# A change to a kernel

A Trainium2 kernel in raw Bass. Each change is traced through the code before it is run; then its result is given, and at the end why.

## The inputs

The reference program's inputs, by name, type and shape:

~~~text
x: float32 [8, 512, 512]
ctx_1024: float32 [8, 512, 512]
g_xattn: float32 [1]
g_ffn: float32 [1]
L0_xattn_Wq: float32 [512, 512]
L0_xattn_bq: float32 [512]
L0_xattn_Wk: float32 [512, 512]
L0_xattn_bk: float32 [512]
L0_xattn_Wv: float32 [512, 512]
L0_xattn_bv: float32 [512]
L0_xattn_Wo: float32 [512, 512]
L0_xattn_bo: float32 [512]
L0_xattn_w1: float32 [64, 3]
L0_xattn_b1: float32 [64]
L0_xattn_w2: float32 [64, 64]
L0_xattn_b2: float32 [64]
L0_xattn_w3: float32 [1, 64]
L0_xattn_b3: float32 [1]
L0_ffn_w1: float32 [2048, 512]
L0_ffn_w2: float32 [512, 2048]
~~~

## The kernel

This version passes the check below. Parts that the changes do not touch are left out, as marked.

~~~python
import math
from contextlib import ExitStack
import concourse.bass as bass
from concourse import mybir
F32 = mybir.dt.float32
F16 = mybir.dt.float16
F8 = mybir.dt.float8e4
ALU = mybir.AluOpType
ACT = mybir.ActivationFunctionType
AX = mybir.AxisListType
P = 128
B, S, D = 8, 512, 512
H, DK = 16, 32
HID = 2048
DH = 64
T = S // P
C = D // P
KC = HID // P
NB = HID // S
G4 = P // DK
EPS = 1e-5
WSCALE = 64.0
QSCALE = 1.0 / math.sqrt(DK)
LOG_T_MIN, LOG_T_MAX = math.log(0.1), math.log(10.0)
SHIFT = 3 * DK
# ... lines 26 to 34 stand in the diff
    def __init__(self, step, first):
        self.step, self.first = step, first
    def __add__(self, n):
        return Turn(self.step, self.first + n)
    def __sub__(self, n):
        return Turn(self.step, self.first - n)
# ... lines 41 to 48 left out
    def wait_ge(self, semaphore, value):
        if not isinstance(value, Turn):
            self.eng.wait_ge(semaphore, value)
            return
        if value.step not in self.fresh:
            if value.step not in self.multiples:
                self.multiples[value.step] = self.eng.alloc_register(f"turn_times_{value.step}")
            self.eng.reg_mul(self.multiples[value.step], self.turn, value.step)
            self.fresh.add(value.step)
        self.eng.reg_add(self.value, self.multiples[value.step], value.first)
        self.eng.wait_ge(semaphore, self.value)
# ... lines 60 to 62 left out
def bank_uses(has_s, has_p, has_b, has_a):
    def some(stage, count, present=True):
        return [(stage, k) for k in range(count)] if present else []
    uses = some("S", 2, has_s) + some("K", C, has_p) + some("V", T, has_p) + some("W", T, has_b)
    uses += some("X", T, has_p) + some("Q", C, has_p) + some("xq", T, has_b)
    if has_b:
        uses += some("up0", NB)
    uses += some("M", 2, has_a)
    if has_b:
        uses += some("up1", NB)
    if has_a:
        uses += [("M", 2)]
# ... lines 75 to 86 stand in the diff
        8: bank_uses(False, False, True, False)}
USES_ALL = len(USES[1])
STARTS = {-1: 0, 0: len(USES[-1]), 1: len(USES[-1]) + len(USES[0])}
STARTS[7] = STARTS[1] + 6 * USES_ALL
STARTS[8] = STARTS[7] + len(USES[7])
def mm_use(i, stage, k=0):
    if isinstance(i, int) and not 1 <= i <= 6:
        n = STARTS[i] + USES[i][stage, k]
        return n % 2, n // 2
    n = STARTS[1] + USES[1][stage, k]
    return n % 2, (i - 1) * (USES_ALL // 2) + n // 2
def nth(b, per, k):
    return (b + 1) * per + k
class Chain:
    def __init__(self, waits, sem, per, b):
        self.waits, self.sem, self.per, self.base, self.n = waits, sem, per, nth(b, per, 0), 0
    def link(self, instruction):
        instruction.then_inc(self.sem, 1)
        self.n += 1
        self.waits.wait_ge(self.sem, self.base + self.n)
# ... lines 107 to 122 left out
def flamingo_kernel(nc, x, ctxT, g_xattn, g_ffn, WqT, bq, WkT, bk, WvT, bv, WoT, bo,
                    w1T, b1, w2T, b2, w3T, b3, f1T, f2T, out):
    with ExitStack() as ctx:
# ... lines 126 to 131 left out
        vbuf = [sb(f"vbuf{p}", [P, T, D]) for p in range(2)]
# ... lines 133 to 135 left out
        f2 = sb("f2", [P, KC, D], F8)
        region1 = sb("region1", [P, 2, T * S])
        probs = region1[:, :, :].rearrange("p s (g q) -> p s g q", g=G4)
        wstage = region1
        stage_q = region1[:, 0, :].bitcast(F16).rearrange("p (l g n) -> p l g n", l=2, g=C)
        xin = region1[:, 1, :].rearrange("p (t n) -> p t n", t=T)
        xq = region1[:, 1, :].rearrange("p (t n) -> p t n", t=T)
        hq = region1[:, 1, :]
        region2 = sb("region2", [P, 6, S])
# ... lines 145 to 151 stand in the diff
        x_hl = region3[:, :, :].bitcast(F16).rearrange("p s (l n) -> p s l n", l=2)
        xqT = region3[:, :, :].bitcast(F16).rearrange("p s (c n) -> p (s c) n", c=2)
        region4 = sb("region4", [P, T * S])
        xT = region4[:, :].bitcast(F16).rearrange("p (l c n) -> p l c n", l=2, c=C)
        yT = xT
# ... lines 157 to 167 left out
        ones32 = sb("ones32", [P, P])
        bv_row = sb("bv_row", [P, D])
# ... lines 170 to 200 left out
        mrow = sb("mrow", [H * T, P], F16)
# ... lines 202 to 209 left out
        out_scale = sb("out_scale", [P, T])
        def bank(name):
            return ctx.enter_context(nc.psum_tensor(name, [P, S], F32))
        a_ps = [bank(f"a_ps{n}") for n in range(2)]
# ... lines 214 to 219 stand in the diff
        f_in, c_in = ([sem(f"{name}{n}") for n in range(2)] for name in ("f_in", "c_in"))
        x_in, res_in = sem("x_in"), sem("res_in")
        qst_in, kst_in, mrow_in = sem("qst_in"), sem("kst_in"), sem("mrow_in")
        out_done = sem("out_done")
# ... lines 224 to 226 left out
        mm_full = [sem(f"mm_full{n}") for n in range(2)]
        mm_free = [sem(f"mm_free{n}") for n in range(2)]
        per = {}
        def per_batch(name, events):
            s = sem(name)
            per[name] = (s, events)
            return s
# ... lines 234 to 240 left out
        o_norm = per_batch("o_norm", C)
# ... lines 242 to 244 left out
        norm_link = per_batch("norm_link", LINKS_NORM)
        res_ready = per_batch("res_ready", 1)
        mv2_done = per_batch("mv2_done", 1)
        var2_eps = per_batch("var2_eps", 1)
        rstd2_done = per_batch("rstd2_done", 1)
# ... lines 250 to 255 stand in the diff
        x_hi_done = per_batch("x_hi_done", T)
        x_lo_done = per_batch("x_lo_done", T)
        c_half = per_batch("c_half", C)
        c_done = per_batch("c_done", C)
        qk_hi_done = per_batch("qk_hi_done", 2 * C)
# ... lines 261 to 263 left out
        logt_done = per_batch("logt_done", 1)
        expt_done = per_batch("expt_done", 1)
        inv2t_done = per_batch("inv2t_done", 1)
        f_link = per_batch("f_link", LINKS_F)
        hq_done = per_batch("hq_done", T)
# ... lines 269 to 276 stand in the diff
            sp_waits = Waits(sp, stood)
            def at(b):
                return b if isinstance(b, int) else sp_waits.turn * b.step + b.first
            def load_x(b):
                if isinstance(b, int) and b == 1:
                    sp_waits.wait_ge(f_tern, 8)
                elif not (isinstance(b, int) and b == 0):
                    sp_waits.wait_ge(set_used, nth(b - 2, SETS, SETS))
# ... lines 285 to 292 left out
            def stack(b, par):
                for stage, dst, s_in, first in ((stage_k, kst[par], kst_in, 0), (stage_q, qst[par], qst_in, C)):
                    sp_waits.wait_ge(qk_lo_done, nth(b, 2 * C, first + C))
                    for slot, part in enumerate((0, 0, 1) if first == 0 else (0, 1, 0)):
                        for g in range(G4):
                            sp.dma_start(dst[slot * DK:(slot + 1) * DK, g * C:(g + 1) * C, :],
                                         stage[g * DK:(g + 1) * DK, part, :, :]).then_inc(s_in, 16)
            def body(i, par):
                has_a, has_b, has_p = stages(i)
# ... lines 302 to 369 left out
        SMALL_LOADS = 12 * 16
        @block.gpsimd
        def _(pool):
            pool_waits = Waits(pool, stood)
# ... lines 374 to 400 left out
            def inverse_deviation(b, mv, mv_done, with_eps, rstd, done):
# ... lines 402 to 404 left out
                pool_waits.wait_ge(with_eps, nth(b, 1, 1))
                pool.tensor_tensor(rstd[:, :], rstd[:, :], neg_half[:, :], ALU.pow).then_inc(done, 1)
            def body(i, par):
                has_a, has_b, has_p = stages(i)
                if isinstance(i, int) and i == 0:
                    pool_waits.wait_ge(setup_dve, SETUP_STEPS)
                if has_b:
                    pool_waits.wait_ge(res_in, i * 16)
                    for t in range(T):
                        ins = pool.tensor_tensor(xres[:, t, :], xres[:, t, :], bo_row[:, :], ALU.add)
                    ins.then_inc(res_ready, 1)
# ... lines 416 to 422 left out
                def split_qk(n):
                    pool_waits.wait_ge(qk_hi_done, nth(i + 1, 2 * C, n + 1))
                    stage = stage_k if n < C else stage_q
                    pool.tensor_tensor(stage[:, 1, n % C, :], qk32[:, n % 2, :], stage[:, 0, n % C, :],
                                       ALU.subtract).then_inc(qk_lo_done, 1)
                def split_x(t):
                    pool_waits.wait_ge(x_hi_done, nth(i + 1, T, t + 1))
                    pool.tensor_tensor(x_hl[:, t % 2, 1, :], xin[:, t, :], x_hl[:, t % 2, 0, :], ALU.subtract) \
                        .then_inc(x_lo_done, 1)
# ... lines 432 to 437 stand in the diff
                if has_b:
                    inverse_deviation(i - 1, mv2, mv2_done, var2_eps, rstd2, rstd2_done)
                if has_p:
                    split_x(2)
                    split_x(3)
                    for n in range(C, 2 * C):
                        split_qk(n)
            iterations(pool, pool_waits, body)
        @block.scalar
        def _(act):
            act_waits = Waits(act, stood)
            def weight_hi(n, name):
                act_waits.wait_ge(w_in[name], 16)
                nc.scalar.activation(w_hi[name][:, :, :].rearrange("p c n -> p (c n)"), w_from[name],
                                     ACT.Copy, scale=WSCALE).then_inc(w_hi_done, 1)
            weight_hi(0, "k")
            weight_hi(1, "v")
            act_waits.wait_ge(small_in, SMALL_LOADS)
# ... lines 456 to 458 left out
            def first_exp(b, k):
                n, t = k // T, k % T
                act_waits.wait_ge(a_max, nth(b, H * T, k + 1))
                act_waits.wait_ge(a_stat, nth(b, H * T, k - 1))
                nc.scalar.activation(etile[:, k % 2, :], a_ps[k % 2][:, :], ACT.Exp,
                                     bias=nmax[:, slot_of(n), t:t + 1], scale=1.0).then_inc(a_exp, 1)
            def second_exp(b, s, g):
                slot = slot_of(G4 * (s // T) + g)
                act_waits.wait_ge(b_full, nth(b, H * T, G4 * s + g + 1))
                if s == 0 and g == 0:
                    act_waits.wait_ge(inv2t_done, nth(b, 1, 1))
                if g == 0:
                    act_waits.wait_ge(set_used, nth(b, SETS, s - 1))
                nc.scalar.activation(probs[:, s % 2, g, :], b_ps[g % 2][:, :], ACT.Exp,
                                     scale=inv2t[:, slot:slot + 1]).then_inc(b_exp, 1)
            def body(i, par):
# ... lines 475 to 482 stand in the diff
                        act_waits.wait_ge(f_in[s % 2], 16 * (s // 2 + 1))
                        nc.scalar.activation(wstage[:, s % 2, :], wstage[:, s % 2, :], ACT.Abs,
                                             accum_out=wabs[:, s // 4, s % 4:s % 4 + 1]).then_inc(f_abs, 1)
                def tiles_a(point):
                    for k in dense_tiles(point) if has_a else ():
                        first_exp(i, k)
                def qk_out(n, stage):
                    kq = 1 if n < C else 0
                    bank_n, before = mm_use(i, stage, n % C)
                    act_waits.wait_ge(mm_full[bank_n], before + 1)
                    if n >= 2:
                        act_waits.wait_ge(qk_lo_done, nth(i + 1, 2 * C, n - 1))
                    nc.scalar.activation(qk32[:, n % 2, :], mm_ps[bank_n][:, :], ACT.Identity,
                                         bias=bqk[:, kq, n % C:n % C + 1],
                                         scale=(1.0 if kq else QSCALE) / WSCALE,
                                         accum_out=qksum[1 - par][:, kq * C + n % C:kq * C + n % C + 1]) \
                        .then_inc(mm_free[bank_n], 1)
                if isinstance(i, int) and i == -1:
                    act_waits.wait_ge(bqk_in, 32)
                for n in range(C):
# ... lines 503 to 510 stand in the diff
                    tiles_a(C + 2 * T + n)
                    if has_p:
                        qk_out(C + n, "Q")
                def mlp(n, hid):
                    bank_n, before = mm_use(i, "M", n + 1)
                    act_waits.wait_ge(mm_full[bank_n], before + 1)
                    nc.scalar.activation(hid[:, :], mm_ps[bank_n][0:DH, 0:H], ACT.Gelu,
                                         bias=b12[:, n:n + 1]).then_inc(mm_free[bank_n], 1)
                def gelus(t):
                    if t >= 2:
                        act_waits.wait_ge(hq_done, nth(i - 1, T, t - 1))
                    if t == 1 and has_p:
                        act_waits.wait_ge(qst_in, (i + 2) * 16 * 3 * G4)
                    for n in range(NB):
                        bank_n, before = mm_use(i, f"up{t}", n)
                        act_waits.wait_ge(mm_full[bank_n], before + 1)
                        nc.scalar.activation(hbuf[t % 2][:, n * S:(n + 1) * S], mm_ps[bank_n][:, :],
                                             ACT.Gelu, scale=xmax[:, 3, t:t + 1]).then_inc(mm_free[bank_n], 1)
# ... lines 529 to 541 stand in the diff
                if has_a:
                    mlp(1, hid2)
                if has_b:
                    for t in range(T):
# ... lines 546 to 548 left out
                if has_a:
                    act_waits.wait_ge(logt_done, nth(i, 1, 1))
                    nc.scalar.activation(expt[:, :], logt[:, :], ACT.Exp, scale=-1.0).then_inc(expt_done, 1)
            iterations(act, act_waits, body)
        @block.vector
        def _(dve):
# ... lines 555 to 557 left out
            for g in range(G4):
                vec.memset(qmask[g * DK:(g + 1) * DK, g:g + 1], 1.0).then_inc(setup_dve, 1)
            for p in range(2):
                vec.memset(kst[p][SHIFT:SHIFT + 1, :, :], 1.0).then_inc(setup_dve, 1)
            def weight_lo(n, name):
                dve_waits.wait_ge(w_hi_done, n + 1)
                vec.scalar_tensor_tensor(out=w_lo[name][:, :, :].rearrange("p c n -> p (c n)"),
                                         in0=w_from[name], scalar=WSCALE,
                                         in1=w_hi[name][:, :, :].rearrange("p c n -> p (c n)"),
                                         op0=ALU.mult, op1=ALU.subtract).then_inc(w_lo_done, 1)
# ... lines 568 to 570 left out
            dve_waits.wait_ge(small_in, SMALL_LOADS)
            vec.tensor_scalar(bqk[:, 0, :], bqk[:, 0, :], QSCALE, None, ALU.mult).then_inc(setup_dve, 1)
            for f, factor in enumerate((1.0 / (S * S), -1.0 / S, 1.0 / (S * (S - 1.0) * (S / 2) ** 2))):
                vec.tensor_scalar(w1r[:, f, :], w1r[:, f, :], factor, None, ALU.mult).then_inc(setup_dve, 1)
            vec.tensor_scalar(w3s[:, :], ones32[0:DH, :], w3c[:, 0:1], None, ALU.mult).then_inc(setup_dve, 1)
            dve_waits.wait_ge(setup_tanh, 1)
            vec.tensor_scalar(bo_row[:, :], bo_row[:, :], tg[:, 0:1], None, ALU.mult).then_inc(setup_dve, 1)
            vec.tensor_scalar(tg_w[:, :], tg[:, 0:1], 1.0 / WSCALE, None, ALU.mult).then_inc(setup_dve, 1)
            vec.tensor_scalar(tg[:, 1:2], tg[:, 1:2], 1.0 / 127.0, None, ALU.mult).then_inc(setup_dve, 1)
            weight_lo(2, "q")
            weight_lo(3, "o")
            def row_max(b, k):
                dve_waits.wait_ge(a_full, nth(b, H * T, k + 1))
                vec.tensor_reduce(nmax[:, slot_of(k // T), k % T:k % T + 1], a_ps[k % 2][:, :], AX.X, ALU.max,
                                  negate=True).then_inc(a_max, 1)
            def row_stat(b, k):
                dve_waits.wait_ge(a_exp, nth(b, H * T, k + 1))
                vec.bn_stats(stat[:, slot_of(k // T) * T + k % T, :], etile[:, k % 2, :]).then_inc(a_stat, 1)
            def tile_a(b, k):
                row_max(b, k)
                if k > 0:
                    row_stat(b, k - 1)
            def normalise(b, G):
                c = Chain(dve_waits, norm_link, LINKS_NORM, b)
# ... lines 595 to 608 stand in the diff
                dve_waits.wait_ge(a_stat, nth(b, H * T, H * T))
                total, diff, square, inv = (mstep[:, k, :] for k in range(4))
                c.link(vec.tensor_tensor(total, stat[:, :, 1], stat[:, :, 4], ALU.add))
                c.link(vec.tensor_tensor(diff, stat[:, :, 1], stat[:, :, 4], ALU.subtract))
                c.link(vec.tensor_tensor(diff, diff, diff, ALU.mult))
# ... lines 614 to 627 left out
            def residual(i, t):
# ... lines 629 to 631 left out
                dve_waits.wait_ge(mm_full[bank_n], before + 1)
                vec.scalar_tensor_tensor(out=xres[:, t, :], in0=mm_ps[bank_n][:, :], scalar=tg_w[:, 0:1],
                                         in1=xres[:, t, :], op0=ALU.mult, op1=ALU.add) \
                    .then_inc(mm_free[bank_n], 1)
# ... lines 636 to 639 left out
            def norm_residual(b, c, has_p):
# ... lines 641 to 644 left out
                for t in range(T):
                    ins = vec.tensor_scalar(xq[:, t, :], xres[:, t, :], mv2[:, t, 0:1], rstd2[:, t:t + 1],
                                            ALU.subtract, ALU.mult)
                c.link(ins)
            def quantise_x(b, c):
# ... lines 650 to 653 left out
                for t in range(T):
                    vec.tensor_scalar(xq[:, t, :], xq[:, t, :], xmax[:, 2, t:t + 1], MAGIC,
                                      ALU.mult, ALU.add).then_inc(xq_done, 1)
                c.end()
            def norm_x(i, t, has_b):
                b = i + 1
                if t == 0 and has_b:
                    dve_waits.wait_ge(y_done, nth(i - 1, C, C))
                if t >= 2:
                    bank_n, before = mm_use(i, "X", t - 2)
                    dve_waits.wait_ge(mm_full[bank_n], before + 1)
                vec.tensor_scalar(x_hl[:, t % 2, 0, :], xin[:, t, :], mv1[:, t, 0:1], rstd1[:, t:t + 1],
# ... lines 666 to 676 stand in the diff
                    ins = vec.bn_stats(st6[:, t, :], xin[:, t, :])
                ins.then_inc(p_link, 1)
                dve_waits.wait_ge(p_link, nth(b, 1, 1))
                dve_waits.stand()
                for t in range(T):
                    ins = vec.bn_aggr(mv1[:, t, :], st6[:, t, :])
                ins.then_inc(mv1_done, 1)
            def qk_hi(i, stage_name, n):
                bank_n, before = mm_use(i, stage_name, n)
# ... lines 686 to 701 stand in the diff
                vec.tensor_scalar(logt[:, :], mm_ps[bank_n][:, 0:H], b3s[:, 0:1], LOG_T_MAX,
                                  ALU.add, ALU.min).then_inc(mm_free[bank_n], 1)
# ... lines 704 to 710 stand in the diff
                                      ALU.subtract).then_inc(mm_free[bank_n], 1)
            def quantise_h(i, t):
                b = i - 1
                c = Chain(dve_waits, f_link, LINKS_F, b)
                c.n = 5 * t
                for n in range(NB):
                    bank_n, before = mm_use(i, f"up{t}", n)
                    dve_waits.wait_ge(mm_free[bank_n], before + 1)
                    ins = vec.tensor_reduce(hmax[:, n:n + 1], hbuf[t % 2][:, n * S:(n + 1) * S], AX.X, ALU.max,
                             apply_absolute_value=True)
                c.link(ins)
                c.link(vec.tensor_reduce(hsc[:, 0:1], hmax[:, :], AX.X, ALU.max))
                c.link(vec.tensor_scalar(hsc[:, 1:2], hsc[:, 0:1], EPS, None, ALU.max))
                vec.tensor_scalar(out_scale[:, t:t + 1], hsc[:, 1:2], s2_127[:, 0:1], None, ALU.mult)
                c.link(vec.reciprocal(hsc[:, 2:3], hsc[:, 1:2]))
                c.link(vec.tensor_scalar(hsc[:, 3:4], hsc[:, 2:3], 127.0, None, ALU.mult))
                vec.tensor_scalar(hq, hbuf[t % 2], hsc[:, 3:4], MAGIC, ALU.mult, ALU.add).then_inc(hq_done, 1)
# ... lines 728 to 734 stand in the diff
                dve_waits.wait_ge(mm_full[bank_n], before + 1)
                vec.scalar_tensor_tensor(out=xres[:, t, :], in0=mm_ps[bank_n][:, :], scalar=out_scale[:, t:t + 1],
                                         in1=xres[:, t, :], op0=ALU.mult, op1=ALU.add) \
                    .then_inc(mm_free[bank_n], 1)
            def ternary_scales():
                dve_waits.wait_ge(f_abs, 8)
                vec.tensor_reduce(wsum[:, :], wabs[:, :, :], AX.X, ALU.add).then_inc(f_sum, 1)
                for n in range(2):
                    bank_n, before = mm_use(0, "S", n)
                    dve_waits.wait_ge(mm_full[bank_n], before + 1)
                    vec.tensor_scalar(wmean[:, n:n + 1], mm_ps[bank_n][:, 0:1], 1.0 / (HID * D), EPS,
                                      ALU.mult, ALU.max).then_inc(mm_free[bank_n], 1)
                for n in range(2):
                    bank_n, before = mm_use(0, "S", n)
                    dve_waits.wait_ge(mm_free[bank_n], before + 1)
# ... lines 750 to 752 left out
                vec.tensor_scalar(whalf[:, 1, :], wmean[:, :], 0.5, None, ALU.mult).then_inc(f_sum, 1)
                dve_waits.wait_ge(f_sum, 2)
            def make_ternary(n):
# ... lines 756 to 760 left out
                dve_waits.wait_ge(f_sum, 3 + n)
                vec.scalar_tensor_tensor(out=dst, in0=w, scalar=whalf[:, 1, k:k + 1], in1=dst,
                                         op0=ALU.is_gt, op1=ALU.subtract, saturate=False).then_inc(f_tern, 1)
# ... lines 764 to 772 stand in the diff
                        if s == 9:
                            ternary_scales()
                        if s >= 10:
                            make_ternary(s - 10)
                if isinstance(i, int) and i == 0:
# ... lines 778 to 781 left out
                def tiles_a(point):
                    for k in dense_tiles(point) if has_a else ():
                        tile_a(i, k)
                for n in range(C):
                    tiles_a(n)
                    if has_p:
                        qk_hi(i, "K", n)
                if has_p:
                    stat_x(i + 1)
# ... lines 791 to 797 stand in the diff
                        if t >= 2:
                            norm_x(i, t - 2, has_b)
                if has_b:
# ... lines 801 to 807 left out
                if has_b:
                    c.link(residual_stat(i, T - 1))
                    dve_waits.stand()
                    for t in range(T):
                        ins = vec.bn_aggr(mv2[:, t, :], st6[:, t, :])
# ... lines 813 to 821 stand in the diff
                    tiles_a(C + 2 * T + n)
                    if has_b and n == 2:
                        c.link(vec.tensor_reduce(xmax[:, 0, :], xq[:, :, :], AX.X, ALU.max,
# ... lines 825 to 828 left out
                if has_a:
                    row_stat(i, H * T - 1)
                if has_b:
                    turned_xq(i)
                if has_a:
# ... lines 834 to 853 stand in the diff
                        .then_inc(inv2t_done, 1)
            iterations(dve, dve_waits, body)
        @block.tensor
        def _(pe):
            pe_waits = Waits(pe, stood)
            mat = nc.tensor.matmul
            def take(i, stage, k=0):
                bank_n, before = mm_use(i, stage, k)
                if not (isinstance(before, int) and before == 0):
                    pe_waits.wait_ge(mm_free[bank_n], before)
                return bank_n
            def drained(i, stage, k=0):
                bank_n, before = mm_use(i, stage, k)
                pe_waits.wait_ge(mm_free[bank_n], before + 1)
            def split_product(bank_n, left, right):
                pairs = [(c, l, r) for c in range(C) for l, r in ((0, 0), (0, 1), (1, 0))]
                for c, l, r in pairs:
                    ins = mat(mm_ps[bank_n][:, :], left[l](c), right[r](c),
                              start=(c, l, r) == pairs[0], stop=(c, l, r) == pairs[-1])
                ins.then_inc(mm_full[bank_n], 1)
            def score_a(b, par, k):
                slot, t = slot_of(k // T), k % T
                pe_waits.wait_ge(a_exp, nth(b, H * T, k - 1))
                mat(a_ps[k % 2][:, :], qst[par][0:SHIFT, slot, t * P:(t + 1) * P], kst[par][0:SHIFT, slot, :],
                    start=True, stop=True).then_inc(a_full, 1)
            def score_b(b, par, s, g):
                slot, k = slot_of(G4 * (s // T) + g), s % T
# ... lines 881 to 899 stand in the diff
                has_a, has_b, has_p = stages(i)
                if has_a:
                    pe_waits.wait_ge(qst_in, (i + 1) * (16 * 3 * G4))
                    pe_waits.wait_ge(kst_in, (i + 1) * (16 * 3 * G4))
                if has_b:
# ... lines 905 to 916 stand in the diff
                        pe_waits.wait_ge(f_sum, 1)
                        for k in range(2):
                            bank_n = take(0, "S", k)
# ... lines 920 to 927 stand in the diff
                first = isinstance(i, int) and i == -1
                if has_p:
                    pe_waits.wait_ge(c_done, nth(i + 1, C, C))
                    if first:
                        pe_waits.wait_ge(w_lo_done, 1)
# ... lines 933 to 939 left out
                if first:
                    pe_waits.wait_ge(w_lo_done, 2)
# ... lines 942 to 947 left out
                if has_b:
                    pe_waits.wait_ge(y_done, nth(i - 1, C, C))
# ... lines 950 to 955 left out
                if has_p:
                    for t in range(T):
                        pe_waits.wait_ge(x_lo_done, nth(i + 1, T, t + 1))
                        bank_n = take(i, "X", t)
                        for l in range(2):
                            for c in range(C):
                                ins = nc.tensor.transpose(mm_16[bank_n][:, l * C + c, :],
# ... lines 963 to 974 left out
                def up(t):
                    for n in range(NB):
                        bank_n = take(i, f"up{t}", n)
                        pe_waits.stand()
                        for c in range(C):
                            ins = mat(mm_ps[bank_n][:, :], xqT[:, c, t * P:(t + 1) * P],
                                      f1[:, c, n * S:(n + 1) * S], start=c == 0, stop=c == C - 1)
                        ins.then_inc(mm_full[bank_n], 1)
                def turn(t):
                    pe_waits.wait_ge(hq_done, nth(i - 1, T, t + 1))
                    low = hq.bitcast(F16).rearrange("p (n r) -> p r n", r=2)[:, 0, :]
                    for r in range(2):
                        bank_n = take(i, f"turn{t}", r)
                        for c in range(KC // 2):
                            k = r * (KC // 2) + c
                            ins = nc.tensor.transpose(mm_16[bank_n][:, c, :], low[:, k * P:(k + 1) * P],
                                                      ident16[:, :])
                        ins.then_inc(mm_full[bank_n], 1)
                def down(t):
                    drained(i, f"turn{t}", 0)
                    drained(i, f"turn{t}", 1)
# ... lines 996 to 1002 stand in the diff
                        pe_waits.wait_ge(xq_done, nth(i - 1, T, t + 1))
                        bank_n = take(i, "xq", t)
                        low = xq[:, t, :].bitcast(F16).rearrange("p (n r) -> p r n", r=2)[:, 0, :]
                        for c in range(C):
                            ins = nc.tensor.transpose(mm_16[bank_n][:, c, :], low[:, c * P:(c + 1) * P], ident16[:, :])
                        ins.then_inc(mm_full[bank_n], 1)
                    drained(i, "xq", T - 2)
                    drained(i, "xq", T - 1)
                    up(0)
                if has_a:
                    if isinstance(i, int) and i == 0:
                        pe_waits.wait_ge(setup_dve, SETUP_STEPS)
                    pe_waits.wait_ge(feat_done, nth(i, 1, 1))
                    bank_n = take(i, "M", 0)
                    pe_waits.stand()
                    nc.tensor.transpose(mm_ps[bank_n][0:H * T, 0:P], nmax[:, :, :].rearrange("p h t -> p (h t)"),
                                        ident32[:, :]).then_inc(mm_full[bank_n], 1)
                    bank_n = take(i, "M", 1)
                    for f in range(3):
                        ins = mat(mm_ps[bank_n][0:DH, 0:H], w1r[:, f, :], feat[:, f, :], start=f == 0, stop=f == 2)
                    ins.then_inc(mm_full[bank_n], 1)
                if has_b:
                    up(1)
                if has_a:
                    drained(i, "M", 1)
                    bank_n = take(i, "M", 2)
                    pe_waits.stand()
                    mat(mm_ps[bank_n][0:DH, 0:H], w2s[:, :], hid1[:, :], start=True, stop=True) \
                        .then_inc(mm_full[bank_n], 1)
# ... lines 1032 to 1037 stand in the diff
                        drained(i, "M", 2)
# ... lines 1039 to 1046 stand in the diff
           L0_xattn_w3, L0_xattn_b3, L0_ffn_w1, L0_ffn_w2):
    import numpy as np
    import concourse.bacc as bacc
    from concourse.bass_utils import run_bass_kernel_spmd
    def transposed(a):
        return np.ascontiguousarray(np.swapaxes(np.asarray(a), -1, -2))
    ins = {
# ... lines 1054 to 1072 left out
~~~

## The check

Each version is built for the chip and then run in the instruction-level simulator with its race detector on. The run must end, and the outputs must be finite and agree with the reference within bounds. A version can fail by a data race, a semaphore race, a deadlock, NaN or inf, wrong values, a read of memory that it has not written, or a refusal by the build. The simulator fills memory that was never written with NaN and refuses most reads of bytes that still belong to an earlier tile.

## Change 1, to the kernel above

~~~diff
--- before.py
+++ after.py
@@ -26,9 +26,9 @@
 MAGIC = float(3 * 2 ** 22 + 0x6600)
 OFFSET = 1536.0
 SETS = C * T
-A_SET = 3
-A_POINTS = 4 * T
-A_DENSE = (H * T - A_SET * SETS) // A_POINTS
+A_SETS = 40
+A_DENSE = (2,) * (C + T) + (1,) * (T + C)
+assert A_SETS + sum(A_DENSE) == H * T
 LINKS_NORM, LINKS_W, LINKS_M, LINKS_F = 5 * C, 6, 11, 5 * T
 SETUP_STEPS = G4 + 2 + 8
 class Turn:
@@ -75,12 +75,13 @@
     for t in range(T):
         if has_b:
             uses += some(f"turn{t}", 2)
+            if t > 0:
+                uses += [(f"down{t - 1}", 0)]
             if t + 2 < T:
                 uses += some(f"up{t + 2}", NB)
         if has_a and t == 0:
             uses += [("M", 3)]
-        if has_b:
-            uses += [(f"down{t}", 0)]
+    uses += some(f"down{T - 1}", 1, has_b)
     return {use: n for n, use in enumerate(uses)}
 USES = {-1: bank_uses(False, True, False, False), 0: bank_uses(True, True, False, True),
         1: bank_uses(False, True, True, True), 7: bank_uses(False, False, True, True),
@@ -145,7 +146,7 @@
         stage_k = region2[:, 0:4, :].bitcast(F16).rearrange("p s (r n) -> p (s r) n", r=2) \
             .rearrange("p (l g) n -> p l g n", l=2)
         qk32 = region2[:, 4:6, :]
-        hT = region2[:, 4:6, :].bitcast(F16).rearrange("p s (k n) -> p (s k) n", n=P)
+        hT = [region2[:, s:s + 2, :].bitcast(F16).rearrange("p s (k n) -> p (s k) n", n=P) for s in (4, 2)]
         region3 = sb("region3", [P, 2, S])
         part_pos = region3[:, 0, :]
         part_neg = region3[:, 1, :]
@@ -214,6 +215,7 @@
         b_ps = [bank(f"b_ps{n}") for n in range(2)]
         o_ps, z_ps = bank("o_ps"), bank("z_ps")
         mm_ps = [bank(f"mm_ps{n}") for n in range(2)]
+        oz_ps = [mm_ps, [o_ps, z_ps]]
         mm_16 = [m[:, :].bitcast(F16).rearrange("p (c n) -> p c n", n=P) for m in mm_ps]
         small_in, bqk_in, ident_in = sem("small_in"), sem("bqk_in"), sem("ident_in")
         w_in = {n: sem(f"w{n}_in") for n in "kvqo"}
@@ -250,6 +252,7 @@
         w_link = per_batch("w_link", LINKS_W)
         xq_done = per_batch("xq_done", T)
         p_link = per_batch("p_link", 1)
+        v_done = per_batch("v_done", 1)
         mv1_done = per_batch("mv1_done", 1)
         var1_eps = per_batch("var1_eps", 1)
         rstd1_done = per_batch("rstd1_done", 1)
@@ -269,8 +272,11 @@
         def slot_of(n):
             return (n % G4) * C + n // G4
         def dense_tiles(point):
-            first = A_SET * SETS + A_DENSE * point
-            return range(first, first + A_DENSE)
+            first = A_SETS + sum(A_DENSE[:point])
+            return range(first, first + A_DENSE[point])
+        def set_tiles(s):
+            first = A_SETS * s // SETS
+            return {g: first + g for g in range(A_SETS * (s + 1) // SETS - first)}
         block = ctx.enter_context(nc.Block())
         @block.sync
         def _(sp):
@@ -432,6 +438,14 @@
                 if has_p:
                     for n in range(C):
                         split_qk(n)
+                    for t in range(T):
+                        if isinstance(i, int) and i == -1 and t == 0:
+                            pool_waits.wait_ge(small_in, SMALL_LOADS)
+                        bank_n, before = mm_use(i, "V", t)
+                        pool_waits.wait_ge(mm_free[bank_n], before + 1)
+                        ins = pool.tensor_tensor(vbuf[1 - par][:, t, :], vbuf[1 - par][:, t, :], bv_row[:, :], ALU.add)
+                        if t == T - 1:
+                            ins.then_inc(v_done, 1)
                     inverse_deviation(i + 1, mv1, mv1_done, var1_eps, rstd1, rstd1_done)
                     split_x(0)
                     split_x(1)
@@ -475,8 +489,8 @@
                 has_a, has_b, has_p = stages(i)
                 for s in range(SETS):
                     for g in range(G4):
-                        if has_a and g < A_SET:
-                            first_exp(i, A_SET * s + g)
+                        if has_a and g in set_tiles(s):
+                            first_exp(i, set_tiles(s)[g])
                         if has_b:
                             second_exp(i - 1, s, g)
                     if isinstance(i, int) and i == 0 and s < 8:
@@ -503,8 +517,20 @@
                     tiles_a(n)
                     if has_p:
                         qk_out(n, "K")
-                for n in range(2 * T):
-                    tiles_a(C + n)
+                for t in range(T):
+                    tiles_a(C + t)
+                    if has_p:
+                        bank_n, before = mm_use(i, "V", t)
+                        act_waits.wait_ge(mm_full[bank_n], before + 1)
+                        nc.scalar.activation(vbuf[1 - par][:, t, :], mm_ps[bank_n][:, :], ACT.Copy,
+                                             scale=1.0 / WSCALE).then_inc(mm_free[bank_n], 1)
+                for t in range(T):
+                    tiles_a(C + T + t)
+                for t in range(T) if has_p else ():
+                    bank_n, before = mm_use(i, "X", t)
+                    act_waits.wait_ge(mm_full[bank_n], before + 1)
+                    nc.scalar.activation(xT[:, :, :, t * P:(t + 1) * P].rearrange("p l c n -> p (l c) n"),
+                                         mm_16[bank_n], ACT.Copy).then_inc(mm_free[bank_n], 1)
                 if isinstance(i, int) and i == -1:
                     act_waits.wait_ge(setup_dve, SETUP_STEPS)
                 for n in range(C):
@@ -529,13 +555,24 @@
                 def hidden_out(t):
                     if t == 0 and has_p:
                         act_waits.wait_ge(qk_lo_done, nth(i + 1, 2 * C, 2 * C))
+                    if t == 1 and has_p:
+                        act_waits.wait_ge(kst_in, (i + 2) * 16 * 3 * G4)
                     bank_n, before = mm_use(i, f"turn{t}", 0)
                     act_waits.wait_ge(mm_full[bank_n], before + 1)
-                    nc.scalar.activation(hT[:, 0:KC // 2, :], mm_16[bank_n], ACT.Copy, bias=-OFFSET) \
+                    nc.scalar.activation(hT[t % 2][:, 0:KC // 2, :], mm_16[bank_n], ACT.Copy, bias=-OFFSET) \
                         .then_inc(mm_free[bank_n], 1)
                 if has_b:
+                    for t in range(1, T, 2):
+                        bank_n, before = mm_use(i, "xq", t)
+                        act_waits.wait_ge(mm_full[bank_n], before + 1)
+                        nc.scalar.activation(xqT[:, :, t * P:(t + 1) * P], mm_16[bank_n][:, 0:C, :], ACT.Copy,
+                                             bias=-OFFSET).then_inc(mm_free[bank_n], 1)
                     gelus(0)
                 if has_a:
+                    bank_n, before = mm_use(i, "M", 0)
+                    act_waits.wait_ge(mm_full[bank_n], before + 1)
+                    nc.scalar.activation(mrow[:, :], mm_ps[bank_n][0:H * T, 0:P], ACT.Copy) \
+                        .then_inc(mm_free[bank_n], 1)
                     mlp(0, hid1)
                 if has_b:
                     gelus(1)
@@ -595,14 +632,14 @@
                 c.n = 5 * G
                 dve_waits.wait_ge(set_used, nth(b, SETS, T * (G + 1)))
                 dve_waits.wait_ge(y_done, nth(b, C, G))
-                c.link(vec.transpose(part_neg, z_ps[:, :]))
+                c.link(vec.transpose(part_neg, oz_ps[G % 2][1][:, :]))
                 c.link(vec.tensor_scalar(zinv[:, :], part_neg.rearrange("p (j c) -> p j c", c=DK)[:, :, 0],
                                          1e-30, None, ALU.max))
                 c.link(vec.reciprocal(zinv[:, :], zinv[:, :]))
                 c.link(vec.transpose(part_neg, zinv[:, :].unsqueeze(2).broadcast_to([P, S // DK, DK])))
-                c.link(vec.scalar_tensor_tensor(out=part_pos, in0=o_ps[:, :], scalar=0.0, in1=part_neg,
+                c.link(vec.scalar_tensor_tensor(out=part_pos, in0=oz_ps[G % 2][0][:, :], scalar=0.0, in1=part_neg,
                                                 op0=ALU.max, op1=ALU.mult))
-                vec.scalar_tensor_tensor(out=part_neg, in0=o_ps[:, :], scalar=0.0, in1=part_neg,
+                vec.scalar_tensor_tensor(out=part_neg, in0=oz_ps[G % 2][0][:, :], scalar=0.0, in1=part_neg,
                                          op0=ALU.min, op1=ALU.mult).then_inc(o_norm, 1)
             def features(b, par):
                 c = Chain(dve_waits, m_link, LINKS_M, b)
@@ -666,11 +703,6 @@
                                   ALU.subtract, ALU.mult)
                 vec.tensor_scalar(xin[:, t, :], xin[:, t, :], mv1[:, t, 0:1], rstd1[:, t:t + 1],
                                   ALU.subtract, ALU.mult).then_inc(x_hi_done, 1)
-            def turned_x(i, t):
-                bank_n, before = mm_use(i, "X", t)
-                dve_waits.wait_ge(mm_full[bank_n], before + 1)
-                vec.tensor_copy(xT[:, :, :, t * P:(t + 1) * P].rearrange("p l c n -> p (l c) n"),
-                                mm_16[bank_n]).then_inc(mm_free[bank_n], 1)
             def stat_x(b):
                 dve_waits.wait_ge(x_in, (b + 1) * 16)
                 for t in range(T):
@@ -686,16 +718,6 @@
                 dve_waits.wait_ge(mm_free[bank_n], before + 1)
                 stage = stage_q if stage_name == "Q" else stage_k
                 vec.tensor_copy(stage[:, 0, n, :], qk32[:, n % 2, :]).then_inc(qk_hi_done, 1)
-            def value_out(i, par, t):
-                bank_n, before = mm_use(i, "V", t)
-                dve_waits.wait_ge(mm_full[bank_n], before + 1)
-                vec.scalar_tensor_tensor(out=vbuf[1 - par][:, t, :], in0=mm_ps[bank_n][:, :],
-                                         scalar=1.0 / WSCALE, in1=bv_row[:, :],
-                                         op0=ALU.mult, op1=ALU.add).then_inc(mm_free[bank_n], 1)
-            def maxima_rows(i):
-                bank_n, before = mm_use(i, "M", 0)
-                dve_waits.wait_ge(mm_full[bank_n], before + 1)
-                vec.tensor_copy(mrow[:, :], mm_ps[bank_n][0:H * T, 0:P]).then_inc(mm_free[bank_n], 1)
             def temperature(i):
                 bank_n, before = mm_use(i, "M", 3)
                 dve_waits.wait_ge(mm_full[bank_n], before + 1)
@@ -704,7 +726,7 @@
                 dve_waits.wait_ge(mm_free[bank_n], before + 1)
                 vec.tensor_scalar(logt[:, :], logt[:, :], LOG_T_MIN, None, ALU.max).then_inc(logt_done, 1)
             def turned_xq(i):
-                for t in range(T):
+                for t in range(0, T, 2):
                     bank_n, before = mm_use(i, "xq", t)
                     dve_waits.wait_ge(mm_full[bank_n], before + 1)
                     vec.tensor_scalar(xqT[:, :, t * P:(t + 1) * P], mm_16[bank_n][:, 0:C, :], OFFSET, None,
@@ -728,7 +750,7 @@
             def turned_h(i, t):
                 bank_n, before = mm_use(i, f"turn{t}", 1)
                 dve_waits.wait_ge(mm_full[bank_n], before + 1)
-                vec.tensor_scalar(hT[:, KC // 2:KC, :], mm_16[bank_n], OFFSET, None, ALU.subtract) \
+                vec.tensor_scalar(hT[t % 2][:, KC // 2:KC, :], mm_16[bank_n], OFFSET, None, ALU.subtract) \
                     .then_inc(mm_free[bank_n], 1)
             def result(i, t):
                 bank_n, before = mm_use(i, f"down{t}")
@@ -764,9 +786,9 @@
             def body(i, par):
                 has_a, has_b, has_p = stages(i)
                 for s in range(SETS):
-                    for g in range(A_SET):
-                        if has_a:
-                            tile_a(i, A_SET * s + g)
+                    for g in range(G4):
+                        if has_a and g in set_tiles(s):
+                            tile_a(i, set_tiles(s)[g])
                         if has_b and g == 0 and s % T == 1 and s > 1:
                             normalise(i - 1, s // T - 1)
                     if isinstance(i, int) and i == 0:
@@ -791,7 +813,6 @@
                 for t in range(T):
                     tiles_a(C + t)
                     if has_p:
-                        value_out(i, par, t)
                         if t == 2:
                             dve_waits.wait_ge(mv1_done, nth(i + 1, 1, 1))
                             dve_waits.wait_ge(rstd1_done, nth(i + 1, 1, 1))
@@ -813,9 +834,8 @@
                     ins.then_inc(mv2_done, 1)
                 if has_p:
                     for t in range(T):
-                        turned_x(i, t)
-                        if t + 2 < T:
-                            norm_x(i, t + 2, has_b)
+                        if t >= 2:
+                            norm_x(i, t, has_b)
                 if has_b:
                     norm_residual(i - 1, c, has_p)
                 for n in range(C):
@@ -834,20 +854,17 @@
                     features(i, par)
                 if has_b:
                     quantise_h(i, 0)
-                if has_a:
-                    maxima_rows(i)
-                if has_b:
-                    turned_h(i, 0)
-                    quantise_h(i, 1)
-                if has_a:
-                    temperature(i)
-                if has_b:
-                    result(i, 0)
-                    for t in range(1, T):
+                for t in range(T):
+                    if has_b:
                         turned_h(i, t)
                         if t + 1 < T:
                             quantise_h(i, t + 1)
-                        result(i, t)
+                        if t > 0:
+                            result(i, t - 1)
+                    if has_a and t == 0:
+                        temperature(i)
+                if has_b:
+                    result(i, T - 1)
                 if has_a:
                     dve_waits.wait_ge(expt_done, nth(i, 1, 1))
                     vec.tensor_scalar(inv2t[:, :], expt[:, :], 0.5 / QSCALE, None, ALU.mult) \
@@ -881,19 +898,24 @@
                 pe_waits.wait_ge(b_exp, nth(b, H * T, G4 * s + g - 1))
                 mat(b_ps[g % 2][:, :], kst[par][0:SHIFT + 1, slot, k * P:(k + 1) * P],
                     qst[par][0:SHIFT + 1, slot, :], start=True, stop=True).then_inc(b_full, 1)
-            def values(b, par, s):
+            def values(i, has_p, b, par, s):
                 G, k = s // T, s % T
                 pe_waits.wait_ge(b_exp, nth(b, H * T, G4 * (s + 1)))
-                if k == 0:
-                    pe_waits.wait_ge(o_norm, nth(b, C, G))
+                if s == 0:
+                    pe_waits.wait_ge(v_done, nth(b, 1, 1))
+                if k == 0 and G > 0:
+                    pe_waits.wait_ge(o_norm, nth(b, C, G - 1))
+                if s == 0:
+                    for stage in (("K", 0), ("K", 1)) if has_p else (("W", 0), ("W", 1)):
+                        take(i, *stage)
                 for g in range(G4):
                     n = G4 * G + g
-                    mat(o_ps[g * DK:(g + 1) * DK, :], vbuf[par][:, k, n * DK:(n + 1) * DK],
+                    mat(oz_ps[G % 2][0][g * DK:(g + 1) * DK, :], vbuf[par][:, k, n * DK:(n + 1) * DK],
                         probs[:, s % 2, g, :], start=k == 0, stop=k == T - 1)
             def denominators(s):
-                k = s % T
+                G, k = s // T, s % T
                 for g in range(G4):
-                    ins = mat(z_ps[g * DK:(g + 1) * DK, :], ones32[:, 0:DK], probs[:, s % 2, g, :],
+                    ins = mat(oz_ps[G % 2][1][g * DK:(g + 1) * DK, :], ones32[:, 0:DK], probs[:, s % 2, g, :],
                               start=k == 0, stop=k == T - 1)
                 ins.then_inc(set_used, 1)
             def body(i, par):
@@ -905,12 +927,12 @@
                     pe_waits.wait_ge(mrow_in, i * 16)
                 for s in range(SETS):
                     for g in range(G4):
-                        if has_a and g < A_SET:
-                            score_a(i, par, A_SET * s + g)
+                        if has_a and g in set_tiles(s):
+                            score_a(i, par, set_tiles(s)[g])
                         if has_b:
                             score_b(i - 1, 1 - par, s, g)
                             if s > 0 and g == 1:
-                                values(i - 1, 1 - par, s - 1)
+                                values(i, has_p, i - 1, 1 - par, s - 1)
                             if s > 0 and g == 3:
                                 denominators(s - 1)
                     if isinstance(i, int) and i == 0 and s == 9:
@@ -920,8 +942,9 @@
                             mat(mm_ps[bank_n][:, 0:1], ones32[:, :], wsum[:, k:k + 1],
                                 start=True, stop=True).then_inc(mm_full[bank_n], 1)
                 if has_b:
-                    values(i - 1, 1 - par, SETS - 1)
+                    values(i, has_p, i - 1, 1 - par, SETS - 1)
                     denominators(SETS - 1)
+                    pe_waits.wait_ge(o_norm, nth(i - 1, C, C - 1))
                 def tiles_a(point):
                     for k in dense_tiles(point) if has_a else ():
                         score_a(i, par, k)
@@ -996,7 +1019,7 @@
                     bank_n = take(i, f"down{t}")
                     pe_waits.stand()
                     for k in range(KC):
-                        ins = mat(mm_ps[bank_n][:, :], hT[:, k, :], f2[:, k, :], start=k == 0, stop=k == KC - 1)
+                        ins = mat(mm_ps[bank_n][:, :], hT[t % 2][:, k, :], f2[:, k, :], start=k == 0, stop=k == KC - 1)
                     ins.then_inc(mm_full[bank_n], 1)
                 if has_b:
                     for t in range(T):
@@ -1032,6 +1055,8 @@
                 for t in range(T):
                     if has_b:
                         turn(t)
+                        if t > 0:
+                            down(t - 1)
                         if t + 2 < T:
                             up(t + 2)
                     if has_a and t == 0:
@@ -1039,8 +1064,8 @@
                         bank_n = take(i, "M", 3)
                         mat(mm_ps[bank_n][:, 0:H], w3s[:, :], hid2[:, :], start=True, stop=True) \
                             .then_inc(mm_full[bank_n], 1)
-                    if has_b:
-                        down(t)
+                if has_b:
+                    down(T - 1)
             iterations(pe, pe_waits, body)
 def kernel(x, ctx_1024, g_xattn, g_ffn, L0_xattn_Wq, L0_xattn_bq, L0_xattn_Wk, L0_xattn_bk, L0_xattn_Wv,
            L0_xattn_bv, L0_xattn_Wo, L0_xattn_bo, L0_xattn_w1, L0_xattn_b1, L0_xattn_w2, L0_xattn_b2,
~~~

### Trace

1. Hunks in order.
 - Constants: A_SETS = 40 tiles in the set loop, A_DENSE gives 2 tiles for points 0-7 and 1 for points 8-15.
 - bank_uses: `down{t-1}` moves after `turn{t}`; the last down goes at the end.
 - hT becomes two views of region2, slots 4-5 and 2-3.
 - oz_ps lets even G use mm_ps and odd G use o_ps/z_ps.
 - New semaphore v_done.
 - dense_tiles and set_tiles.
 - Pool: four bias adds on vbuf, placed before `inverse_deviation(i + 1, mv1, ...)`.
 - ACT: takes the V copies, X copies, odd xq copies and mrow.
 - DVE: normalise reads oz_ps; turned_x, value_out and maxima_rows are gone; turned_xq is halved; the tail is reordered.
 - PE: values and denominators use oz_ps, new waits on v_done, o_norm and mm_free; down is delayed.

2. Tile counts. H*T = 64 and 40 + 16 + 8 = 64, so the assert holds. set_tiles(0): first 0, 40*1//16 = 2 tiles (0, 1). s = 1: first 2, end 5, three tiles. s = 15: first 37, end 40. g never passes 2. Point 7: first = 40 + 14 = 54, tiles 54 and 55. Point 15: tile 63. Each tile occurs once, in rising order on PE, ACT and DVE.

3. Bank parity. The full body: K, V, W, X, Q, xq give 24, up0 28, M 30, up1 34, M2 35, turn0 37, up2 41, M3 42, turn1 44, down0 45, up3 49, turn2 51, down1 52, turn3 54, down2 55, down3 56. That is even, so `(i - 1) * (USES_ALL // 2)` holds. PE issues turn, down(t-1), up(t+2), M3, the same order. STARTS[0] = 16 and STARTS[1] = 16 + 22 = 38.

4. mm_ps as accumulators for G = 0 and 2. Could they overlap the ordinary uses? At s == 0 `take(i, *stage)` waits for both banks to be free; K0/K1 or W0/W1 are indeed the first two uses of a body with has_b. Before the dense part PE waits `o_norm ... C - 1`, three norms, which covers G = 0, 1 and 2. G = 3 lies in o_ps/z_ps, and the next G = 1 comes after the norm of G = 0 of the next batch, issued on DVE after G = 3's norm. No overlap is visible.

5. v_done. `nth(b, 1, 1)` for b = 0 is 2, from one increment in body -1. mv1_done counts in the same form, and per_batch registers both; the code that gives the starting offset is left out. SETUP_STEPS = 14 is met by 4 qmask, 2 kst and 8 scalings, none on bv_row, so Pool reading bv_row after small_in agrees with the old use. Pool touches only SBUF here. vbuf[1 - par] is read by values(i-1) and then rewritten by ACT after mm_full of V; matmuls complete in program order by the Trainium skill's TensorE page, so those reads are over.

6. Does the new Pool position fit the DVE and ACT orders? The lines are these.
 - Pool, body i: split_qk(0..3); then for each t `pool_waits.wait_ge(mm_free[bank_n], before + 1)` for V t and the add; only then `inverse_deviation(i + 1, mv1, mv1_done, var1_eps, rstd1, rstd1_done)`.
 - ACT: `for t in range(T): tiles_a(C + t)` and then the V t copy, whose then_inc is the mm_free that Pool awaits.
 - DVE: `for t in range(T): tiles_a(C + t)`, and at t == 2 `dve_waits.wait_ge(rstd1_done, nth(i + 1, 1, 1))` before norm_x.

7. Body -1 first: has_a is false by USES[-1], so tiles_a is empty. ACT copies V0 to V3 with no DVE help, Pool adds, rstd1 is made, DVE passes t == 2. No trouble there.

8. Body 0: USES[0] is bank_uses(True, True, False, True), so has_p and has_a hold.
 - DVE at t = 0: tiles 48 and 49 (point 4: 40 + 8). At t = 1: tiles 50, 51. At t = 2: tiles 52, 53, giving a_max = 64 + 54 = 118. Then it waits for rstd1_done = nth(1, 1, 1) = 3.
 - Pool: V3 of body 0 is use 16 + 9 = 25, so bank 1, before = 12, wait mm_free[1] >= 13. V1 is use 23, which lifts bank 1 to 12. Only V3's copy gives 13.
 - ACT at t = 3: tiles_a(7) calls first_exp(0, 54), which waits a_max >= nth(0, 64, 55) = 119. The V3 copy stands behind it.
 - DVE would give 119 in tile_a(0, 54), inside its t = 3 trip, behind the rstd1_done wait.

9. Can anything break this ring? rstd1_done is the increment on Pool's pow inside inverse_deviation, and the other call uses rstd2_done. DVE's a_max comes only from row_max. ACT, VectorE and GpSimd queues are FIFO by the Trainium skill's TensorE page, so the V3 copy cannot pass first_exp(54), nor can row_max(54) pass the wait. The ring is DVE (rstd1_done) to Pool (mm_free of V3) to ACT (a_max 119) to DVE. In the earlier version V was drained on DVE itself and Pool's rstd1 did not depend on V at all, so the ring is new. One dense tile at point 7 would suffice to close it.

10. Is another fault met earlier? In body -1 the ACT X copies write xT with drains before qk_out "Q", and norm_x(2), norm_x(3) wait on mm_full of X 0 and X 1, which guards x_hl reuse. Copy from PSUM to SBUF f16 is a legal ScalarE read and write. hT's second half (slots 2-3 of stage_k) is guarded by the kst_in wait on ACT for t = 1; DVE's half for t = 1 has no printed kst_in wait of its own, but its `mm_full` of turn 1 does not by itself depend on ACT's hidden_out. PE issues turn1 after M3, and hq_done of t = 1; the ordering with gelus(1), which waits only for qst_in, is not closed by the printed lines. That would be a possible race in body 1 and beyond, later than body 0.

11. Weighing: the ring of step 9 holds on every schedule and is reached in body 0, before any has_b code runs. The possible hT race lies after it. The forecast is that all engines stop in body 0 with DVE, Pool and ACT waiting on one another.

Verdict before the run: it deadlocks (chance of passing: 3 in 100).

### Result

The version deadlocked.

~~~text
DeadlockException: Deadlock detected!
simulate(): machine quiescent with 36 timeline(s) still parked — deadlock:
  core 0 I-1159: parked on SemWait { wait: SyncWait { sync_type: semaphore, id: 130, ant_name: Some("a_max"), wait_mode: sem_ge_imm, wait_value: Some(119), wait_reg: None }, receive_overhead_ns: 4 }
  core 0 I-161: parked on SemWait { wait: SyncWait { sync_type: semaphore, id: 157, ant_name: Some("qk_lo_done"), wait_mode: sem_ge_imm, wait_value: Some(24), wait_reg: None }, receive_overhead_ns: 0 }
  core 0 I-3547: parked on SemWait { wait: SyncWait { sync_type: semaphore, id: 151, ant_name: Some("rstd1_done"), wait_mode: sem_ge_imm, wait_value: Some(3), wait_reg: None }, receive_overhead_ns: 7 }
[cut]
~~~

## Trying a fix

Step 9's ring is confirmed: `a_max` 119 is ACT's `first_exp(0, 54)`, `rstd1_done` 3 is DVE's wait; the cut message omits Pool. SP's `qk_lo_done` 24 is downstream. Pool's V adds must follow everything DVE awaits, so the end of its `has_p` work suits.

~~~diff
--- before.py
+++ after.py
@@ -439,4 +439,14 @@
                     for n in range(C):
                         split_qk(n)
+                    inverse_deviation(i + 1, mv1, mv1_done, var1_eps, rstd1, rstd1_done)
+                    split_x(0)
+                    split_x(1)
+                if has_b:
+                    inverse_deviation(i - 1, mv2, mv2_done, var2_eps, rstd2, rstd2_done)
+                if has_p:
+                    split_x(2)
+                    split_x(3)
+                    for n in range(C, 2 * C):
+                        split_qk(n)
                     for t in range(T):
                         if isinstance(i, int) and i == -1 and t == 0:
@@ -447,14 +457,4 @@
                         if t == T - 1:
                             ins.then_inc(v_done, 1)
-                    inverse_deviation(i + 1, mv1, mv1_done, var1_eps, rstd1, rstd1_done)
-                    split_x(0)
-                    split_x(1)
-                if has_b:
-                    inverse_deviation(i - 1, mv2, mv2_done, var2_eps, rstd2, rstd2_done)
-                if has_p:
-                    split_x(2)
-                    split_x(3)
-                    for n in range(C, 2 * C):
-                        split_qk(n)
             iterations(pool, pool_waits, body)
         @block.scalar
~~~

Pool now makes `rstd1` without V, so DVE passes t == 2 and reaches tile 54; the V counts are long met when the adds run. PE still waits for `v_done` before reading `vbuf`. The remaining risk is a fault the ring hid: DVE's half of `hT[1]` lies over `stage_k` and is covered only by the `qst_in` wait in `gelus(1)`, which may or may not order the earlier `kst` reads. Chance of passing: 66 in 100.

The patched version passed the check.

The run confirms that the deadlock is gone in the simulator; the patched version was not run on a chip. The patch cures the fault with no new wait and keeps the change, giving up only the adds' early place. "must follow everything DVE awaits" is too strong: by the printed waits, a place just behind the `mv1` deviation opens the ring too (not run). "may or may not order" is answered by printed lines. ACT's `qst_in` wait stands before the `up1` drains, which `quantise_h(i, 1)` awaits; `turn(1)` and `turned_h(i, 1)` follow through `hq_done` and `mm_full`. In `stack`, SP issues the DMAs that read `stage_k` before those that fill `qst`, all over 32 partitions and so over the same 16 rings of one queue. Within one ring a later packet's write comes after an earlier packet's read, so the full `qst_in` count follows the reads of `stage_k`.

## Why change 1 failed

The deciding rule is code order on in-order engines: a wait blocks every later instruction of its engine, so a signal on which that wait itself depends, directly or through other engines, has to stand in front of it. The Trainium skill's TensorE page states strict FIFO for ScalarE and VectorE and per-core FIFO for GPSIMD, so a chip would hang as well (not run).

Before the change `value_out` stood in DVE's own order, ahead of the `t == 2` wait for V0 to V2 and behind it for V3, and nothing in Pool's deviation needed it.

The trace in hindsight. The trace's forecast was right; steps 8 and 9 decided it.

Step 4 is false in "the next G = 1 comes after the norm of G = 0 of the next batch". For G = 1 PE waits for `o_norm` at nth(b, C, 0), which covers all four norms of the previous batch and none of its own. That still protects `o_ps` and `z_ps`, last read by the previous batch's norm of G = 3.

Step 5 left the counter offsets to omitted lines. Step 10 is false in that the order behind DVE's half of `hT[1]` "is not closed by the printed lines": the `qst_in` wait and the ring order given above close it. The patched version keeps that code, and its run reported no race. The failing run stopped before any `has_b` body, so it settles nothing there.

To carry over. When a drain moves to another engine and an in-order third engine waits for it, check whether that third engine still owes a signal on which the draining engine's earlier instructions depend, directly or through another engine. Place the new wait behind every such signal.
